# Preparation of the pair kernels reworked: larger steps staged in borrowed buffers, spread over the head and early units of chunk 0, with every chunk reading the split kernels back from DRAM

A Trainium2 kernel in raw Bass, reviewed for correctness before it was run.

## The reference

~~~python
import numpy as np
import jax
import jax.numpy as jnp
def _softmax(x, axis=-1):
    return jax.nn.softmax(x, axis=axis)
def _gelu(x):
    return jax.nn.gelu(x, approximate=True)
def _silu(x):
    return jax.nn.silu(x)
def _sigmoid(x):
    return jax.nn.sigmoid(x)
def _layernorm(x, axis=-1, eps=1e-05):
    m = jnp.mean(x, axis=axis, keepdims=True)
    v = jnp.var(x, axis=axis, keepdims=True)
    return (x - m) / jnp.sqrt(v + eps)
def _scatter_add(tgt, idx, src, axis=0):
    return tgt.at[idx].add(src)
def _segment_sum(src, seg, n):
    return jax.ops.segment_sum(src, seg, n)
kernel_name = 'mk_dlrm_tower_d1_rec_r8_52bc2c'
def setup_inputs(seed: int=0):
    np.random.seed(seed)
    _w = jnp.asarray
    def _rec_inputs():
        import jax
        import jax.numpy as jnp
        _tk = jax.random.key(seed)
        dense_ctx = jax.random.normal(jax.random.fold_in(_tk, 190), (2048, 16), jnp.float32)
        ids = jnp.stack([jax.random.randint(jax.random.fold_in(_tk, 200 + f), (2048,), 0, v, jnp.int32) for f, v in enumerate([1250, 1000, 125000, 1000, 125000, 1250, 12500, 125000, 1000, 1250, 1250, 12500, 12500, 1000, 1250, 12500, 12500, 1000, 1000, 12500, 12500, 1000, 12500, 1000, 1250, 1000, 1250, 1250, 1000, 1250, 1000, 1000])], axis=1)
        tbl_0 = 0.05 * jax.random.normal(jax.random.fold_in(_tk, 500 + 0), (1250, 64), jnp.float32)
        tbl_1 = 0.05 * jax.random.normal(jax.random.fold_in(_tk, 500 + 1), (1000, 64), jnp.float32)
        tbl_2 = 0.05 * jax.random.normal(jax.random.fold_in(_tk, 500 + 2), (125000, 64), jnp.float32)
        tbl_3 = 0.05 * jax.random.normal(jax.random.fold_in(_tk, 500 + 3), (1000, 64), jnp.float32)
        tbl_4 = 0.05 * jax.random.normal(jax.random.fold_in(_tk, 500 + 4), (125000, 64), jnp.float32)
        tbl_5 = 0.05 * jax.random.normal(jax.random.fold_in(_tk, 500 + 5), (1250, 64), jnp.float32)
        tbl_6 = 0.05 * jax.random.normal(jax.random.fold_in(_tk, 500 + 6), (12500, 64), jnp.float32)
        tbl_7 = 0.05 * jax.random.normal(jax.random.fold_in(_tk, 500 + 7), (125000, 64), jnp.float32)
        tbl_8 = 0.05 * jax.random.normal(jax.random.fold_in(_tk, 500 + 8), (1000, 64), jnp.float32)
        tbl_9 = 0.05 * jax.random.normal(jax.random.fold_in(_tk, 500 + 9), (1250, 64), jnp.float32)
        tbl_10 = 0.05 * jax.random.normal(jax.random.fold_in(_tk, 500 + 10), (1250, 64), jnp.float32)
        tbl_11 = 0.05 * jax.random.normal(jax.random.fold_in(_tk, 500 + 11), (12500, 64), jnp.float32)
        tbl_12 = 0.05 * jax.random.normal(jax.random.fold_in(_tk, 500 + 12), (12500, 64), jnp.float32)
        tbl_13 = 0.05 * jax.random.normal(jax.random.fold_in(_tk, 500 + 13), (1000, 64), jnp.float32)
        tbl_14 = 0.05 * jax.random.normal(jax.random.fold_in(_tk, 500 + 14), (1250, 64), jnp.float32)
        tbl_15 = 0.05 * jax.random.normal(jax.random.fold_in(_tk, 500 + 15), (12500, 64), jnp.float32)
        tbl_16 = 0.05 * jax.random.normal(jax.random.fold_in(_tk, 500 + 16), (12500, 64), jnp.float32)
        tbl_17 = 0.05 * jax.random.normal(jax.random.fold_in(_tk, 500 + 17), (1000, 64), jnp.float32)
        tbl_18 = 0.05 * jax.random.normal(jax.random.fold_in(_tk, 500 + 18), (1000, 64), jnp.float32)
        tbl_19 = 0.05 * jax.random.normal(jax.random.fold_in(_tk, 500 + 19), (12500, 64), jnp.float32)
        tbl_20 = 0.05 * jax.random.normal(jax.random.fold_in(_tk, 500 + 20), (12500, 64), jnp.float32)
        tbl_21 = 0.05 * jax.random.normal(jax.random.fold_in(_tk, 500 + 21), (1000, 64), jnp.float32)
        tbl_22 = 0.05 * jax.random.normal(jax.random.fold_in(_tk, 500 + 22), (12500, 64), jnp.float32)
        tbl_23 = 0.05 * jax.random.normal(jax.random.fold_in(_tk, 500 + 23), (1000, 64), jnp.float32)
        tbl_24 = 0.05 * jax.random.normal(jax.random.fold_in(_tk, 500 + 24), (1250, 64), jnp.float32)
        tbl_25 = 0.05 * jax.random.normal(jax.random.fold_in(_tk, 500 + 25), (1000, 64), jnp.float32)
        tbl_26 = 0.05 * jax.random.normal(jax.random.fold_in(_tk, 500 + 26), (1250, 64), jnp.float32)
        tbl_27 = 0.05 * jax.random.normal(jax.random.fold_in(_tk, 500 + 27), (1250, 64), jnp.float32)
        tbl_28 = 0.05 * jax.random.normal(jax.random.fold_in(_tk, 500 + 28), (1000, 64), jnp.float32)
        tbl_29 = 0.05 * jax.random.normal(jax.random.fold_in(_tk, 500 + 29), (1250, 64), jnp.float32)
        tbl_30 = 0.05 * jax.random.normal(jax.random.fold_in(_tk, 500 + 30), (1000, 64), jnp.float32)
        tbl_31 = 0.05 * jax.random.normal(jax.random.fold_in(_tk, 500 + 31), (1000, 64), jnp.float32)
        _rk = jax.random.fold_in(_tk, 7)
        W_top1 = 0.0428746 * jax.random.normal(jax.random.fold_in(_tk, 801), (544, 512), jnp.float32)
        W_top2 = 0.0441942 * jax.random.normal(jax.random.fold_in(_tk, 802), (512, 256), jnp.float32)
        W_top3 = 0.0625 * jax.random.normal(jax.random.fold_in(_tk, 803), (256, 1), jnp.float32)
        b_top1 = jnp.zeros((512,), jnp.float32)
        b_top2 = jnp.zeros((256,), jnp.float32)
        return (dense_ctx, ids, tbl_0, tbl_1, tbl_2, tbl_3, tbl_4, tbl_5, tbl_6, tbl_7, tbl_8, tbl_9, tbl_10, tbl_11, tbl_12, tbl_13, tbl_14, tbl_15, tbl_16, tbl_17, tbl_18, tbl_19, tbl_20, tbl_21, tbl_22, tbl_23, tbl_24, tbl_25, tbl_26, tbl_27, tbl_28, tbl_29, tbl_30, tbl_31, W_top1, b_top1, W_top2, b_top2, W_top3)
    dense_ctx, ids, tbl_0, tbl_1, tbl_2, tbl_3, tbl_4, tbl_5, tbl_6, tbl_7, tbl_8, tbl_9, tbl_10, tbl_11, tbl_12, tbl_13, tbl_14, tbl_15, tbl_16, tbl_17, tbl_18, tbl_19, tbl_20, tbl_21, tbl_22, tbl_23, tbl_24, tbl_25, tbl_26, tbl_27, tbl_28, tbl_29, tbl_30, tbl_31, W_top1, b_top1, W_top2, b_top2, W_top3 = _rec_inputs()
    def _L0_rec_setup():
        import jax, jax.numpy as jnp
        import numpy as np
        B, F, D = (512, 32, 64)
        II, JJ = np.triu_indices(F, k=1)
        P = II.shape[0]
        key = jax.random.key(seed)
        kx, kk = jax.random.split(key)
        x = jax.random.normal(kx, (B, F, D), dtype=jnp.float32)
        kernels = jax.random.normal(kk, (P, D, D), dtype=jnp.float32) * 0.001
        return {'x': x, 'kernels': kernels}
    _L0_rec_all = _L0_rec_setup()
    _L0_rec_in = {k: v for k, v in _L0_rec_all.items() if k in ('kernels',)}
    del _L0_rec_all
    return {'dense_ctx': dense_ctx, 'ids': ids, 'tbl_0': tbl_0, 'tbl_1': tbl_1, 'tbl_2': tbl_2, 'tbl_3': tbl_3, 'tbl_4': tbl_4, 'tbl_5': tbl_5, 'tbl_6': tbl_6, 'tbl_7': tbl_7, 'tbl_8': tbl_8, 'tbl_9': tbl_9, 'tbl_10': tbl_10, 'tbl_11': tbl_11, 'tbl_12': tbl_12, 'tbl_13': tbl_13, 'tbl_14': tbl_14, 'tbl_15': tbl_15, 'tbl_16': tbl_16, 'tbl_17': tbl_17, 'tbl_18': tbl_18, 'tbl_19': tbl_19, 'tbl_20': tbl_20, 'tbl_21': tbl_21, 'tbl_22': tbl_22, 'tbl_23': tbl_23, 'tbl_24': tbl_24, 'tbl_25': tbl_25, 'tbl_26': tbl_26, 'tbl_27': tbl_27, 'tbl_28': tbl_28, 'tbl_29': tbl_29, 'tbl_30': tbl_30, 'tbl_31': tbl_31, 'W_top1': W_top1, 'b_top1': b_top1, 'W_top2': W_top2, 'b_top2': b_top2, 'W_top3': W_top3, 'L0_rec_kernels': _L0_rec_in['kernels']}
def reference(dense_ctx, ids, tbl_0, tbl_1, tbl_2, tbl_3, tbl_4, tbl_5, tbl_6, tbl_7, tbl_8, tbl_9, tbl_10, tbl_11, tbl_12, tbl_13, tbl_14, tbl_15, tbl_16, tbl_17, tbl_18, tbl_19, tbl_20, tbl_21, tbl_22, tbl_23, tbl_24, tbl_25, tbl_26, tbl_27, tbl_28, tbl_29, tbl_30, tbl_31, W_top1, b_top1, W_top2, b_top2, W_top3, L0_rec_kernels):
    import jax
    import jax.numpy as jnp
    def _L0_rec_ref(x, kernels):
        import jax, jax.numpy as jnp
        import numpy as np
        B, F, D = (512, 32, 64)
        II, JJ = np.triu_indices(F, k=1)
        P = II.shape[0]
        z = jnp.sum(x, axis=-1)
        xi = x[:, II, :]
        xj = x[:, JJ, :]
        outer = jnp.einsum('bpd,pde,bpe->bp', xi, kernels, xj)
        return jnp.concatenate([z, outer], axis=1)
    e = jnp.stack([tbl_0[ids[:, 0]], tbl_1[ids[:, 1]], tbl_2[ids[:, 2]], tbl_3[ids[:, 3]], tbl_4[ids[:, 4]], tbl_5[ids[:, 5]], tbl_6[ids[:, 6]], tbl_7[ids[:, 7]], tbl_8[ids[:, 8]], tbl_9[ids[:, 9]], tbl_10[ids[:, 10]], tbl_11[ids[:, 11]], tbl_12[ids[:, 12]], tbl_13[ids[:, 13]], tbl_14[ids[:, 14]], tbl_15[ids[:, 15]], tbl_16[ids[:, 16]], tbl_17[ids[:, 17]], tbl_18[ids[:, 18]], tbl_19[ids[:, 19]], tbl_20[ids[:, 20]], tbl_21[ids[:, 21]], tbl_22[ids[:, 22]], tbl_23[ids[:, 23]], tbl_24[ids[:, 24]], tbl_25[ids[:, 25]], tbl_26[ids[:, 26]], tbl_27[ids[:, 27]], tbl_28[ids[:, 28]], tbl_29[ids[:, 29]], tbl_30[ids[:, 30]], tbl_31[ids[:, 31]]], axis=1)
    z = _L0_rec_ref(e, L0_rec_kernels)
    z = z.reshape(z.shape[0], -1)
    h = jnp.concatenate([z, dense_ctx], axis=1)
    h = jnp.maximum(h @ W_top1 + b_top1, 0.0)
    h = jnp.maximum(h @ W_top2 + b_top2, 0.0)
    y = h @ W_top3
    return y
_drawn_inputs = setup_inputs
def setup_inputs(seed=0):
    import zlib
    import numpy as np
    out = dict(_drawn_inputs(seed))
    spreads = {'b_top1': (0.0, 0.1), 'b_top2': (0.0, 0.1)}
    factors = {'L0_rec_kernels': 64.0}
    for name, (base, spread) in spreads.items():
        noise = np.random.default_rng([zlib.crc32(name.encode()), seed]).standard_normal(out[name].shape)
        drawn = base * np.exp(spread * noise) if base else spread * noise
        out[name] = jnp.asarray(drawn.astype(out[name].dtype))
    for name, factor in factors.items():
        out[name] = (out[name] * factor).astype(out[name].dtype)
    return out
~~~

## The kernel before

This version passed the check below.

~~~python
from contextlib import ExitStack
import concourse.bass as bass
from concourse import mybir
ALU = mybir.AluOpType
ACT = mybir.ActivationFunctionType
F32 = mybir.dt.float32
F32R = mybir.dt.float32r
I32 = mybir.dt.int32
P = 128
FEATURES = 32
D = 64
BATCH = 2048
DENSE = 16
H1 = 512
H2 = 256
CHUNK = 512
CHUNKS = BATCH // CHUNK
TILES = CHUNK // P
ROWS = FEATURES // 2
UNITS = [(m, a) for m in range(ROWS) for a in range(m + 1)]
NU = len(UNITS)
NB = NU // 2
LEFT = FEATURES - 1
KGROUPS = sum(2 * m + 1 for m in range(ROWS))
KBLOCK = 4
KBLOCKS = KGROUPS // KBLOCK
KCOLS = KBLOCK * P
KSLOTS = 4
GSLOTS = 4
XSLOTS = 4
TSLOTS = 3
PSLOTS = 4
ZGROUPS = 64
ZBANKS = -(-2 * NU // ZGROUPS)
Z_LAST_ROWS = 2 * (2 * NU % ZGROUPS) // 4
PAIR_PAD = 32
def unit_at(m, a):
    return m * (m + 1) // 2 + a
def k_groups(u):
    m, a = UNITS[u]
    return [m * m + 2 * a] if a == m else [m * m + 2 * a, m * m + 2 * a + 1]
K_LAST_UNIT = [next(u for u in range(NU) if KBLOCK * b + KBLOCK - 1 in k_groups(u)) for b in range(KBLOCKS)]
MLP_STEPS = ("h1 first", "h1 second", "h2", "y")
MLP_AT = {0: "h1 first", 2: "h1 second", 6: "h2", 9: "y"}
def chunk_order(first):
    order = [("turn", 0)] if first else [("turn", 0), ("turn", 1)]
    for u, (m, a) in enumerate(UNITS):
        if first:
            turn = m + 1 if a == max(0, m - 3) else ROWS
        else:
            turn = m + 2 if a == 0 else ROWS
            if u in MLP_AT:
                order.append(("mlp", MLP_AT[u]))
        if turn < ROWS:
            order.append(("turn", turn))
        order.append(("unit", u))
        if u % 2 == 1 and u >= 3:
            order.append(("sum", (u - 3) // 2))
    return order + [("sum", NB - 1), ("dense", 0)]
def psum_slots(first):
    users = [e for e in chunk_order(first) if e[0] in ("unit", "mlp")]
    return {e: (n % TSLOTS, users[n - TSLOTS] if n >= TSLOTS else None) for n, e in enumerate(users)}
K_SPLIT_AT = {}
for _b in range(KSLOTS, KBLOCKS):
    K_SPLIT_AT.setdefault(K_LAST_UNIT[_b - KSLOTS] + 1, []).append(_b)
def wait(eng, sem, c, per_chunk, n):
    if isinstance(c, int) and c * per_chunk + n <= 0:
        return
    eng.wait_ge(sem, c * per_chunk + n)
def program(nc, ids, dense, tables, kg, w1, w2, columns, y):
    ctx = ExitStack()
    with ctx:
        def sb(name, shape, dt=F32):
            return ctx.enter_context(nc.sbuf_tensor(name, shape, dt))
        def sem(name):
            return ctx.enter_context(nc.semaphore(name))
        x_hi = sb("x_hi", [P, LEFT, CHUNK], F32R)
        x_lo = sb("x_lo", [P, LEFT, CHUNK], F32R)
        x_pair = sb("x_pair", [P, XSLOTS, CHUNK])
        x_rows = sb("x_rows", [P, GSLOTS, TILES, 2 * D])
        k_ring = sb("k_ring", [P, KSLOTS, KCOLS], F32R)
        product = sb("product", [P, PSLOTS, 2, CHUNK])
        w1_sb = sb("w1_sb", [P, ZBANKS, H1])
        w2_sb = sb("w2_sb", [P, H1 // P, H2])
        columns_sb = sb("columns_sb", [P, H1 // P + 2 * (H2 // P)])
        b1_sb, b2_sb, w3_sb = columns_sb[:, 0:4], columns_sb[:, 4:6], columns_sb[:, 6:8]
        z_sb = sb("z_sb", [P, ZBANKS, CHUNK])
        h1_sb = sb("h1_sb", [P, H1 // P, CHUNK])
        h2_sb = sb("h2_sb", [P, H2 // P, CHUNK])
        ident = sb("ident", [P, P])
        selector = sb("selector", [P, 62])
        ids_sb = sb("ids_sb", [P, FEATURES * TILES], I32)
        dense_sb = sb("dense_sb", [P, TILES, PAIR_PAD])
        k_raw = h1_sb
        y_sb = h1_sb[0:1, 0, :]
        ps_t = ctx.enter_context(nc.psum_tensor("ps_t", [P, 2 * TSLOTS, CHUNK], F32))
        ps_z = ctx.enter_context(nc.psum_tensor("ps_z", [P, CHUNK], F32))
        ps_x = ctx.enter_context(nc.psum_tensor("ps_x", [P, CHUNK], F32))
        k_store = nc.dram_tensor("k_store", (P, KGROUPS * P), F32, kind="Internal").ap()
        weights_in = sem("weights_in")
        ones_set = sem("ones_set")
        consts_set = sem("consts_set")
        selector_set = sem("selector_set")
        ids_in = sem("ids_in")
        dense_in = sem("dense_in")
        gathered = [sem(f"gathered{s}") for s in range(GSLOTS)]
        may_gather = sem("may_gather")
        turned = sem("turned")
        hi_ready = sem("hi_ready")
        lo_ready = sem("lo_ready")
        x_ready = sem("x_ready")
        pair_ready = sem("pair_ready")
        k_raw_in = [sem(f"k_raw_in{s}") for s in range(KSLOTS)]
        k_hi_ready = sem("k_hi_ready")
        k_split = sem("k_split")
        k_stored = [sem(f"k_stored{s}") for s in range(KSLOTS)]
        k_loaded = [sem(f"k_loaded{s}") for s in range(KSLOTS)]
        t_ready = sem("t_ready")
        product_ready = sem("product_ready")
        sums_done = sem("sums_done")
        dense_free = sem("dense_free")
        z_copied = sem("z_copied")
        h1_summed = sem("h1_summed")
        h1_ready = sem("h1_ready")
        h2_summed = sem("h2_summed")
        h2_ready = sem("h2_ready")
        y_summed = sem("y_summed")
        y_ready = sem("y_ready")
        y_stored = sem("y_stored")
        WEIGHTS = 3 * 16
        block = ctx.enter_context(nc.Block())
        @block.sync
        def _(sp):
            for b in range(KBLOCKS + 2):
                if b < KBLOCKS:
                    if b >= KSLOTS:
                        sp.wait_ge(k_split, b - KSLOTS + 1)
                    for half in range(2):
                        sp.dma_start(k_raw[half * D:half * D + D, b % KSLOTS, :],
                                     kg[:, b * KCOLS:(b + 1) * KCOLS]).then_inc(k_raw_in[b % KSLOTS], 16)
                if b == 1:
                    sp.dma_start(w1_sb[:], w1.rearrange("(k p) n -> p k n", p=P)).then_inc(weights_in, 16)
                    sp.dma_start(w2_sb[:], w2.rearrange("(k p) n -> p k n", p=P)).then_inc(weights_in, 16)
                    sp.dma_start(columns_sb[:], columns).then_inc(weights_in, 16)
                if b >= 2:
                    o = b - 2
                    sp.wait_ge(k_split, o + 1)
                    sp.dma_start(k_store[:, o * KCOLS:(o + 1) * KCOLS],
                                 k_ring[:, o % KSLOTS, :].bitcast(F32)).then_inc(k_stored[o % KSLOTS], 16)
            for s in range(KSLOTS):
                sp.wait_ge(k_stored[s], 16 * (KBLOCKS // KSLOTS))
            with sp.Fori(1, CHUNKS) as c:
                for b in range(KBLOCKS):
                    if b < KSLOTS:
                        wait(sp, t_ready, c - 1, NU, K_LAST_UNIT[KBLOCKS + b - KSLOTS] + 1)
                    else:
                        wait(sp, t_ready, c, NU, K_LAST_UNIT[b - KSLOTS] + 1)
                    sp.dma_start(k_ring[:, b % KSLOTS, :].bitcast(F32),
                                 k_store[:, b * KCOLS:(b + 1) * KCOLS]).then_inc(k_loaded[b % KSLOTS], 16)
        @block.gpsimd
        def _(pool):
            nc.gpsimd.memset(ident[:], 1.0).then_inc(ones_set, 1)
            pool.wait_ge(ones_set, 1)
            nc.gpsimd.affine_select(out=ident[:], in_=ident[:], compare_op=ALU.is_equal, fill=0.0, base=0,
                                    pattern=[[-1, P]], channel_multiplier=1).then_inc(consts_set, 1)
            pool.wait_ge(consts_set, 1)
            with pool.Fori(0, CHUNKS) as c:
                pool.dma_start(ids_sb[:], ids[bass.ds(c * P, P), :]).then_inc(ids_in, 16)
                pool.wait_ge(ids_in, c * 16 + 16)
                pool.sem_inc(may_gather, 1)
                for m in range(ROWS):
                    if m >= GSLOTS:
                        pool.wait_ge(turned, c * ROWS + m - GSLOTS + 1)
                        pool.sem_inc(may_gather, 1)
                    for f in (2 * m, 2 * m + 1):
                        for t in range(TILES):
                            n = f * TILES + t
                            at = (f % 2) * D
                            nc.gpsimd.indirect_dma_start(
                                x_rows[:, m % GSLOTS, t, at:at + D], None, tables[f],
                                bass.IndirectOffsetOnAxis(ap=ids_sb[:, n:n + 1], axis=0),
                            ).then_inc(gathered[m % GSLOTS], 16)
                pool.wait_ge(dense_free, c + 1)
                pool.dma_start(dense_sb[:, :, Z_LAST_ROWS:Z_LAST_ROWS + DENSE],
                               dense[bass.ds(c * P, P), :].rearrange("p (t k) -> p t k", k=DENSE),
                               ).then_inc(dense_in, 16)
                pool.wait_ge(turned, c * ROWS + ROWS)
        def chunk_tensor(pe, c, first):
            slots = psum_slots(first)
            def turn(m):
                uses = ROWS // GSLOTS
                wait(pe, gathered[m % GSLOTS], c, 32 * TILES * uses, 32 * TILES * (m // GSLOTS + 1))
                wait(pe, pair_ready, c, ROWS, m)
                for t in range(TILES):
                    ins = pe.transpose(ps_x[:, t * P:(t + 1) * P], x_rows[:, m % GSLOTS, t, :], ident[:])
                ins.then_inc(turned, 1)
            def slot_free(user):
                slot, before = slots[user]
                if before is None:
                    wait(pe, product_ready, c, NU, 0)
                elif before[0] == "unit":
                    wait(pe, product_ready, c, NU, before[1] + 1)
                elif before[1] == "h1 first":
                    wait(pe, h1_ready, c, H1 // P, 2 - H1 // P)
                elif before[1] == "h1 second":
                    wait(pe, h1_ready, c, H1 // P, 0)
                elif before[1] == "h2":
                    wait(pe, h2_ready, c, H2 // P, 0)
                else:
                    wait(pe, y_ready, c, 1, 0)
                return slot
            def stage1(u):
                m, a = UNITS[u]
                slot = slot_free(("unit", u))
                if a == m:
                    wait(pe, x_ready, c, LEFT, 2 * m + 1)
                elif a == m - 1:
                    wait(pe, x_ready, c, LEFT, 2 * m)
                for g, k in enumerate(k_groups(u)):
                    b, at = divmod(k, KBLOCK)
                    if at == 0:
                        if first:
                            pe.wait_ge(k_split, b + 1)
                        else:
                            wait(pe, k_loaded[b % KSLOTS], c - 1, 16 * (KBLOCKS // KSLOTS),
                                 16 * (b // KSLOTS + 1))
                    weights = k_ring[:, b % KSLOTS, at * P:(at + 1) * P]
                    bank = ps_t[:, 2 * slot + g, :]
                    pe.matmul(bank, weights, x_hi[:, 2 * a + g, :], start=True, stop=False)
                    ins = pe.matmul(bank, weights, x_lo[:, 2 * a + g, :], start=False, stop=True)
                ins.then_inc(t_ready, 1)
            def stage2(n):
                wait(pe, product_ready, c, NU, 2 * n + 2)
                bank, at = divmod(4 * n, ZGROUPS)
                if at == 0:
                    wait(pe, z_copied, c, ZBANKS, bank)
                pair = at // 4
                for k in range(4):
                    u, g = 2 * n + k // 2, k % 2
                    m, a = UNITS[u]
                    moving = x_pair[:, m % XSLOTS, :] if a == m and g == 1 else product[:, u % PSLOTS, g, :]
                    ins = pe.matmul(ps_z[32 * k:32 * k + 32, :], selector[:, 30 - 2 * pair:62 - 2 * pair],
                                    moving, start=(pair == 0),
                                    stop=(pair == ZGROUPS // 4 - 1 or (n == NB - 1 and k > 0)))
                ins.then_inc(sums_done, 1)
            def add_dense():
                wait(pe, dense_in, c, 16, 16)
                for t in range(TILES):
                    ins = pe.matmul(ps_z[0:32, t * P:(t + 1) * P], dense_sb[:, t, :], ident[:],
                                    start=False, stop=(t == TILES - 1))
                ins.then_inc(dense_free, 1)
            for what, n in chunk_order(first):
                if what == "turn":
                    turn(n)
                elif what == "unit":
                    stage1(n)
                elif what == "sum":
                    stage2(n)
                elif what == "mlp":
                    mlp_tensor(pe, c - 1, n, slot_free((what, n)))
                else:
                    add_dense()
        def mlp_tensor(pe, c, step, slot):
            if step in ("h1 first", "h1 second"):
                for bank in range(2):
                    n = bank + 2 * (step == "h1 second")
                    for k in range(ZBANKS):
                        if n == 0:
                            wait(pe, z_copied, c, ZBANKS, k + 1)
                        ins = pe.matmul(ps_t[:, 2 * slot + bank, :], w1_sb[:, k, n * P:(n + 1) * P],
                                        z_sb[:, k, :], start=(k == 0), stop=(k == ZBANKS - 1))
                    ins.then_inc(h1_summed, 1)
            elif step == "h2":
                for n in range(H2 // P):
                    for k in range(H1 // P):
                        if n == 0:
                            wait(pe, h1_ready, c, H1 // P, k + 1)
                        ins = pe.matmul(ps_t[:, 2 * slot + n, :], w2_sb[:, k, n * P:(n + 1) * P],
                                        h1_sb[:, k, :], start=(k == 0), stop=(k == H1 // P - 1))
                    ins.then_inc(h2_summed, 1)
            else:
                for k in range(H2 // P):
                    wait(pe, h2_ready, c, H2 // P, k + 1)
                    ins = pe.matmul(ps_t[0:1, 2 * slot, :], w3_sb[:, k:k + 1], h2_sb[:, k, :],
                                    start=(k == 0), stop=(k == H2 // P - 1))
                ins.then_inc(y_summed, 1)
        @block.tensor
        def _(pe):
            pe.wait_ge(consts_set, 1)
            pe.wait_ge(selector_set, 3)
            chunk_tensor(pe, 0, True)
            pe.wait_ge(weights_in, WEIGHTS)
            with pe.Fori(1, CHUNKS) as c:
                chunk_tensor(pe, c, False)
            pe.wait_ge(product_ready, CHUNKS * NU)
            for slot, step in enumerate(MLP_STEPS):
                if slot >= TSLOTS:
                    pe.wait_ge(h1_ready, CHUNKS * (H1 // P))
                mlp_tensor(pe, CHUNKS - 1, step, slot % TSLOTS)
        def chunk_vector(dve, c, first):
            slots = psum_slots(first)
            def split_x(m):
                for f in range(2 * m, min(2 * m + 2, LEFT)):
                    lanes = slice((f % 2) * D, (f % 2) * D + D)
                    wait(dve, hi_ready, c, LEFT, f + 1)
                    dve.tensor_tensor(x_lo[lanes, f, :], x_pair[lanes, m % XSLOTS, :], x_hi[lanes, f, :],
                                      ALU.subtract).then_inc(lo_ready, 1)
            def split_k(b):
                dve.wait_ge(k_hi_ready, b + 1)
                dve.tensor_tensor(k_ring[D:P, b % KSLOTS, :], k_raw[D:P, b % KSLOTS, :],
                                  k_ring[D:P, b % KSLOTS, :], ALU.subtract).then_inc(k_split, 1)
            def multiply(u):
                m, a = UNITS[u]
                wait(dve, t_ready, c, NU, u + 1)
                if a == 0:
                    wait(dve, pair_ready, c, ROWS, m + 1)
                if u >= PSLOTS:
                    wait(dve, sums_done, c, NB, (u - PSLOTS) // 2 + 1)
                elif u == 0 and not first:
                    wait(dve, sums_done, c, NB, 0)
                slot = 2 * slots[("unit", u)][0]
                right = x_pair[:, m % XSLOTS, :]
                if a == m:
                    ins = dve.tensor_tensor(product[:, u % PSLOTS, 0, :], ps_t[:, slot, :], right, ALU.mult)
                else:
                    ins = dve.tensor_tensor(product[:, u % PSLOTS, :, :], ps_t[:, slot:slot + 2, :],
                                            x_pair[:, m % XSLOTS:m % XSLOTS + 1, :].to_broadcast([P, 2, CHUNK]),
                                            ALU.mult)
                ins.then_inc(product_ready, 1)
            if first:
                for b in range(KSLOTS):
                    split_k(b)
            turned_pairs = []
            for what, n in chunk_order(first):
                if what == "unit":
                    while turned_pairs and turned_pairs[0] <= UNITS[n][0]:
                        split_x(turned_pairs.pop(0))
                    multiply(n)
                if what in ("unit", "mlp"):
                    while turned_pairs:
                        split_x(turned_pairs.pop(0))
                if what == "turn":
                    turned_pairs.append(n)
                elif what == "unit" and first:
                    for b in K_SPLIT_AT.get(n, []):
                        split_k(b)
        @block.vector
        def _(dve):
            dve.memset(selector[:], 0.0).then_inc(selector_set, 1)
            dve.memset(dense_sb[:], 0.0).then_inc(dense_free, 1)
            dve.wait_ge(selector_set, 1)
            dve.memset(selector[0:D, 30:31], 1.0).then_inc(selector_set, 1)
            dve.memset(selector[D:P, 31:32], 1.0).then_inc(selector_set, 1)
            chunk_vector(dve, 0, True)
            with dve.Fori(1, CHUNKS) as c:
                chunk_vector(dve, c, False)
        def chunk_scalar(act, c, first):
            slots = psum_slots(first)
            def copy_x(m):
                wait(act, turned, c, ROWS, m + 1)
                if m >= XSLOTS:
                    last = unit_at(m - XSLOTS, m - XSLOTS)
                    wait(act, product_ready, c, NU, last + 1)
                    wait(act, sums_done, c, NB, last // 2 + 1)
                elif m == 0 and not first:
                    wait(act, product_ready, c, NU, 0)
                    wait(act, sums_done, c, NB, 0)
                pair = x_pair[:, m % XSLOTS, :]
                act.copy(pair, ps_x[:]).then_inc(pair_ready, 1)
                wait(act, pair_ready, c, ROWS, m + 1)
                features = range(2 * m, min(2 * m + 2, LEFT))
                own = [slice((f % 2) * D, (f % 2) * D + D) for f in features]
                other = [slice((1 - f % 2) * D, (1 - f % 2) * D + D) for f in features]
                for f, lanes in zip(features, own):
                    act.copy(x_hi[lanes, f, :], pair[lanes, :]).then_inc(hi_ready, 1)
                for f, lanes, far in zip(features, own, other):
                    act.copy(x_hi[far, f, :], pair[lanes, :])
                for f, lanes, far in zip(features, own, other):
                    wait(act, lo_ready, c, LEFT, f + 1)
                    act.copy(x_lo[far, f, :], x_lo[lanes, f, :]).then_inc(x_ready, 1)
            def round_k(b):
                wait(act, k_raw_in[b % KSLOTS], 0, 0, 32 * (b // KSLOTS + 1))
                if b >= KSLOTS:
                    act.wait_ge(t_ready, K_LAST_UNIT[b - KSLOTS] + 1)
                    act.wait_ge(k_stored[b % KSLOTS], 16 * (b // KSLOTS))
                act.copy(k_ring[:, b % KSLOTS, :], k_raw[:, b % KSLOTS, :]).then_inc(k_hi_ready, 1)
            def copy_z(k):
                if k < ZBANKS - 1:
                    wait(act, sums_done, c, NB, (k + 1) * ZGROUPS // 4)
                else:
                    wait(act, dense_free, c, 1, 2)
                act.copy(z_sb[:, k, :], ps_z[:]).then_inc(z_copied, 1)
            if first:
                for b in range(KSLOTS):
                    round_k(b)
            for what, n in chunk_order(first):
                if what == "turn":
                    copy_x(n)
                elif what == "unit" and first:
                    for b in K_SPLIT_AT.get(n, []):
                        round_k(b)
                elif what == "sum" and (n + 1) % (ZGROUPS // 4) == 0:
                    copy_z((n + 1) // (ZGROUPS // 4) - 1)
                elif what == "mlp":
                    mlp_scalar(act, c - 1, n, slots[(what, n)][0])
                elif what == "dense":
                    copy_z(ZBANKS - 1)
                    if not first:
                        wait(act, y_stored, c, 16, 0)
        def mlp_scalar(act, c, step, slot):
            if step in ("h1 first", "h1 second"):
                for bank in range(2):
                    n = bank + 2 * (step == "h1 second")
                    wait(act, h1_summed, c, H1 // P, n + 1)
                    act.activation(h1_sb[:, n, :], ps_t[:, 2 * slot + bank, :], ACT.Relu,
                                   bias=b1_sb[:, n:n + 1]).then_inc(h1_ready, 1)
            elif step == "h2":
                for n in range(H2 // P):
                    wait(act, h2_summed, c, H2 // P, n + 1)
                    act.activation(h2_sb[:, n, :], ps_t[:, 2 * slot + n, :], ACT.Relu,
                                   bias=b2_sb[:, n:n + 1]).then_inc(h2_ready, 1)
            else:
                wait(act, y_summed, c, 1, 1)
                act.copy(y_sb, ps_t[0:1, 2 * slot, :]).then_inc(y_ready, 1)
                wait(act, y_ready, c, 1, 1)
                act.dma_start(y[:, bass.ds(c * CHUNK, CHUNK)], y_sb).then_inc(y_stored, 16)
        @block.scalar
        def _(act):
            chunk_scalar(act, 0, True)
            act.wait_ge(weights_in, WEIGHTS)
            with act.Fori(1, CHUNKS) as c:
                chunk_scalar(act, c, False)
            for slot, step in enumerate(MLP_STEPS):
                mlp_scalar(act, CHUNKS - 1, step, slot % TSLOTS)
            act.wait_ge(y_stored, 16 * CHUNKS)
def pair_index(i, j):
    return i * (FEATURES - 1) - i * (i - 1) // 2 + j - i - 1
def kernel(**inputs):
    import numpy as np
    import concourse.bacc as bacc
    from concourse.bass_utils import run_bass_kernel_spmd
    k = np.asarray(inputs["L0_rec_kernels"])
    kg = np.zeros((D, KGROUPS, 2, D), k.dtype)
    w1 = np.asarray(inputs["W_top1"])
    w1_rows = np.zeros((ZBANKS * P, H1), w1.dtype)
    for u, (m, a) in enumerate(UNITS):
        for g in range(2):
            n = 2 * u + g
            row = (n // ZGROUPS) * P + (n % 4) * 32 + 2 * ((n % ZGROUPS) // 4)
            for half in range(2):
                i, j = 2 * a + g, 2 * m + half
                if a == m and g == 1:
                    w1_rows[row + half] = w1[j]
                elif i < j:
                    kg[:, k_groups(u)[g], half] = k[pair_index(i, j)]
                    w1_rows[row + half] = w1[FEATURES + pair_index(i, j)]
    dense_row = (ZBANKS - 1) * P + Z_LAST_ROWS
    w1_rows[dense_row:dense_row + DENSE] = w1[-DENSE:]
    ids = np.asarray(inputs["ids"]).reshape(CHUNKS, TILES, P, FEATURES).transpose(0, 2, 3, 1)
    dense = np.asarray(inputs["dense_ctx"]).reshape(CHUNKS, TILES, P, DENSE).transpose(0, 2, 1, 3)
    columns = np.concatenate([np.asarray(inputs[n]).reshape(-1, P) for n in ("b_top1", "b_top2", "W_top3")]).T
    arrays = {
        "ids": np.ascontiguousarray(ids).reshape(CHUNKS * P, FEATURES * TILES),
        "dense": np.ascontiguousarray(dense).reshape(CHUNKS * P, TILES * DENSE),
        "kg": kg.reshape(D, KGROUPS * P),
        "w1": w1_rows,
        "w2": np.asarray(inputs["W_top2"]),
        "columns": np.ascontiguousarray(columns),
    }
    for f in range(FEATURES):
        arrays[f"tbl_{f}"] = np.asarray(inputs[f"tbl_{f}"])
    nc = bacc.Bacc("TRN2", target_bir_lowering=False, num_devices=1)
    ap = {n: nc.dram_tensor(n, v.shape, mybir.dt.from_np(v.dtype), kind="ExternalInput").ap()
          for n, v in arrays.items()}
    y = nc.dram_tensor("y", (1, BATCH), F32, kind="ExternalOutput").ap()
    program(nc, ap["ids"], ap["dense"], [ap[f"tbl_{f}"] for f in range(FEATURES)], ap["kg"],
            ap["w1"], ap["w2"], ap["columns"], y)
    result = run_bass_kernel_spmd(nc, [arrays], core_ids=[0])
    return result.results[0]["y"].reshape(BATCH, 1)
~~~

## The change

The high/low split of the pair kernels used to run in 64 small blocks inside `k_ring`, tied to the consumption of chunk 0. The new version does it in 16 steps of four blocks, using all 128 partitions, staged in parts of `z_sb` and `x_hi` that chunk 0 does not need yet. ScalarE loads, rounds and stores, VectorE subtracts, and SyncE refills `k_ring` from `k_store` in the same way for every chunk. Three steps run ahead of the chunk and one more goes with each of the first thirteen units, so preparation should finish early and overlap with the first products.

~~~diff
--- before.py
+++ after.py
@@ -59,11 +59,17 @@
     return order + [("sum", NB - 1), ("dense", 0)]
 def psum_slots(first):
     users = [e for e in chunk_order(first) if e[0] in ("unit", "mlp")]
     return {e: (n % TSLOTS, users[n - TSLOTS] if n >= TSLOTS else None) for n, e in enumerate(users)}
-K_SPLIT_AT = {}
-for _b in range(KSLOTS, KBLOCKS):
-    K_SPLIT_AT.setdefault(K_LAST_UNIT[_b - KSLOTS] + 1, []).append(_b)
+PREP_BLOCKS = 4
+PREP_STEPS = KBLOCKS // PREP_BLOCKS
+PREP_COLS = PREP_BLOCKS * KCOLS // 2
+PREP_HEAD = 3
+PREP_FEATURE = LEFT - 8
+def prep_steps(n, what):
+    if what == "head":
+        return range(PREP_HEAD)
+    return [PREP_HEAD + n] if what == "unit" and PREP_HEAD + n < PREP_STEPS else []
 def wait(eng, sem, c, per_chunk, n):
     if isinstance(c, int) and c * per_chunk + n <= 0:
         return
     eng.wait_ge(sem, c * per_chunk + n)
@@ -90,9 +96,11 @@
         ident = sb("ident", [P, P])
         selector = sb("selector", [P, 62])
         ids_sb = sb("ids_sb", [P, FEATURES * TILES], I32)
         dense_sb = sb("dense_sb", [P, TILES, PAIR_PAD])
-        k_raw = h1_sb
+        k_raw = z_sb[:, 0:4, :].rearrange("p (s h) n -> p s (h n)", s=2)
+        k_hi = x_hi[:, PREP_FEATURE:PREP_FEATURE + 4, :].rearrange("p (s h) n -> p s (h n)", s=2)
+        k_lo = x_hi[:, PREP_FEATURE + 4:PREP_FEATURE + 8, :].rearrange("p (s h) n -> p s (h n)", s=2)
         y_sb = h1_sb[0:1, 0, :]
         ps_t = ctx.enter_context(nc.psum_tensor("ps_t", [P, 2 * TSLOTS, CHUNK], F32))
         ps_z = ctx.enter_context(nc.psum_tensor("ps_z", [P, CHUNK], F32))
         ps_x = ctx.enter_context(nc.psum_tensor("ps_x", [P, CHUNK], F32))
@@ -109,12 +117,12 @@
         hi_ready = sem("hi_ready")
         lo_ready = sem("lo_ready")
         x_ready = sem("x_ready")
         pair_ready = sem("pair_ready")
-        k_raw_in = [sem(f"k_raw_in{s}") for s in range(KSLOTS)]
+        k_raw_in = [sem(f"k_raw_in{s}") for s in range(2)]
         k_hi_ready = sem("k_hi_ready")
         k_split = sem("k_split")
-        k_stored = [sem(f"k_stored{s}") for s in range(KSLOTS)]
+        k_stored = [sem(f"k_stored{s}") for s in range(2)]
         k_loaded = [sem(f"k_loaded{s}") for s in range(KSLOTS)]
         t_ready = sem("t_ready")
         product_ready = sem("product_ready")
         sums_done = sem("sums_done")
@@ -127,37 +135,29 @@
         y_summed = sem("y_summed")
         y_ready = sem("y_ready")
         y_stored = sem("y_stored")
         WEIGHTS = 3 * 16
+        STORES = 4 * 16
         block = ctx.enter_context(nc.Block())
         @block.sync
         def _(sp):
-            for b in range(KBLOCKS + 2):
-                if b < KBLOCKS:
-                    if b >= KSLOTS:
-                        sp.wait_ge(k_split, b - KSLOTS + 1)
-                    for half in range(2):
-                        sp.dma_start(k_raw[half * D:half * D + D, b % KSLOTS, :],
-                                     kg[:, b * KCOLS:(b + 1) * KCOLS]).then_inc(k_raw_in[b % KSLOTS], 16)
-                if b == 1:
-                    sp.dma_start(w1_sb[:], w1.rearrange("(k p) n -> p k n", p=P)).then_inc(weights_in, 16)
-                    sp.dma_start(w2_sb[:], w2.rearrange("(k p) n -> p k n", p=P)).then_inc(weights_in, 16)
-                    sp.dma_start(columns_sb[:], columns).then_inc(weights_in, 16)
-                if b >= 2:
-                    o = b - 2
-                    sp.wait_ge(k_split, o + 1)
-                    sp.dma_start(k_store[:, o * KCOLS:(o + 1) * KCOLS],
-                                 k_ring[:, o % KSLOTS, :].bitcast(F32)).then_inc(k_stored[o % KSLOTS], 16)
-            for s in range(KSLOTS):
-                sp.wait_ge(k_stored[s], 16 * (KBLOCKS // KSLOTS))
+            sp.dma_start(w1_sb[:], w1.rearrange("(k p) n -> p k n", p=P)).then_inc(weights_in, 16)
+            sp.dma_start(w2_sb[:], w2.rearrange("(k p) n -> p k n", p=P)).then_inc(weights_in, 16)
+            sp.dma_start(columns_sb[:], columns).then_inc(weights_in, 16)
+            def load_k(c, b):
+                if b >= KSLOTS:
+                    wait(sp, t_ready, c, NU, K_LAST_UNIT[b - KSLOTS] + 1)
+                elif not isinstance(c, int):
+                    wait(sp, t_ready, c - 1, NU, K_LAST_UNIT[KBLOCKS + b - KSLOTS] + 1)
+                sp.dma_start(k_ring[:, b % KSLOTS, :].bitcast(F32),
+                             k_store[:, b * KCOLS:(b + 1) * KCOLS]).then_inc(k_loaded[b % KSLOTS], 16)
+            for b in range(KBLOCKS):
+                s = b // PREP_BLOCKS
+                sp.wait_ge(k_stored[s % 2], STORES * (s // 2 + 1))
+                load_k(0, b)
             with sp.Fori(1, CHUNKS) as c:
                 for b in range(KBLOCKS):
-                    if b < KSLOTS:
-                        wait(sp, t_ready, c - 1, NU, K_LAST_UNIT[KBLOCKS + b - KSLOTS] + 1)
-                    else:
-                        wait(sp, t_ready, c, NU, K_LAST_UNIT[b - KSLOTS] + 1)
-                    sp.dma_start(k_ring[:, b % KSLOTS, :].bitcast(F32),
-                                 k_store[:, b * KCOLS:(b + 1) * KCOLS]).then_inc(k_loaded[b % KSLOTS], 16)
+                    load_k(c, b)
         @block.gpsimd
         def _(pool):
             nc.gpsimd.memset(ident[:], 1.0).then_inc(ones_set, 1)
             pool.wait_ge(ones_set, 1)
@@ -218,13 +218,10 @@
                     wait(pe, x_ready, c, LEFT, 2 * m)
                 for g, k in enumerate(k_groups(u)):
                     b, at = divmod(k, KBLOCK)
                     if at == 0:
-                        if first:
-                            pe.wait_ge(k_split, b + 1)
-                        else:
-                            wait(pe, k_loaded[b % KSLOTS], c - 1, 16 * (KBLOCKS // KSLOTS),
-                                 16 * (b // KSLOTS + 1))
+                        wait(pe, k_loaded[b % KSLOTS], c, 16 * (KBLOCKS // KSLOTS),
+                             16 * (b // KSLOTS + 1))
                     weights = k_ring[:, b % KSLOTS, at * P:(at + 1) * P]
                     bank = ps_t[:, 2 * slot + g, :]
                     pe.matmul(bank, weights, x_hi[:, 2 * a + g, :], start=True, stop=False)
                     ins = pe.matmul(bank, weights, x_lo[:, 2 * a + g, :], start=False, stop=True)
@@ -304,12 +301,12 @@
                     lanes = slice((f % 2) * D, (f % 2) * D + D)
                     wait(dve, hi_ready, c, LEFT, f + 1)
                     dve.tensor_tensor(x_lo[lanes, f, :], x_pair[lanes, m % XSLOTS, :], x_hi[lanes, f, :],
                                       ALU.subtract).then_inc(lo_ready, 1)
-            def split_k(b):
-                dve.wait_ge(k_hi_ready, b + 1)
-                dve.tensor_tensor(k_ring[D:P, b % KSLOTS, :], k_raw[D:P, b % KSLOTS, :],
-                                  k_ring[D:P, b % KSLOTS, :], ALU.subtract).then_inc(k_split, 1)
+            def split_k(s):
+                dve.wait_ge(k_hi_ready, s + 1)
+                dve.tensor_tensor(k_lo[:, s % 2, :], k_raw[:, s % 2, :], k_hi[:, s % 2, :],
+                                  ALU.subtract).then_inc(k_split, 1)
             def multiply(u):
                 m, a = UNITS[u]
                 wait(dve, t_ready, c, NU, u + 1)
                 if a == 0:
@@ -326,13 +323,13 @@
                     ins = dve.tensor_tensor(product[:, u % PSLOTS, :, :], ps_t[:, slot:slot + 2, :],
                                             x_pair[:, m % XSLOTS:m % XSLOTS + 1, :].to_broadcast([P, 2, CHUNK]),
                                             ALU.mult)
                 ins.then_inc(product_ready, 1)
-            if first:
-                for b in range(KSLOTS):
-                    split_k(b)
             turned_pairs = []
-            for what, n in chunk_order(first):
+            for what, n in [("head", 0)] + chunk_order(first):
+                if first:
+                    for s in prep_steps(n, what):
+                        split_k(s)
                 if what == "unit":
                     while turned_pairs and turned_pairs[0] <= UNITS[n][0]:
                         split_x(turned_pairs.pop(0))
                     multiply(n)
@@ -340,11 +337,8 @@
                     while turned_pairs:
                         split_x(turned_pairs.pop(0))
                 if what == "turn":
                     turned_pairs.append(n)
-                elif what == "unit" and first:
-                    for b in K_SPLIT_AT.get(n, []):
-                        split_k(b)
         @block.vector
         def _(dve):
             dve.memset(selector[:], 0.0).then_inc(selector_set, 1)
             dve.memset(dense_sb[:], 0.0).then_inc(dense_free, 1)
@@ -357,8 +351,11 @@
         def chunk_scalar(act, c, first):
             slots = psum_slots(first)
             def copy_x(m):
                 wait(act, turned, c, ROWS, m + 1)
+                if first and m == PREP_FEATURE // 2:
+                    for s in range(2):
+                        act.wait_ge(k_stored[s], STORES * (PREP_STEPS // 2))
                 if m >= XSLOTS:
                     last = unit_at(m - XSLOTS, m - XSLOTS)
                     wait(act, product_ready, c, NU, last + 1)
                     wait(act, sums_done, c, NB, last // 2 + 1)
@@ -377,29 +374,49 @@
                     act.copy(x_hi[far, f, :], pair[lanes, :])
                 for f, lanes, far in zip(features, own, other):
                     wait(act, lo_ready, c, LEFT, f + 1)
                     act.copy(x_lo[far, f, :], x_lo[lanes, f, :]).then_inc(x_ready, 1)
-            def round_k(b):
-                wait(act, k_raw_in[b % KSLOTS], 0, 0, 32 * (b // KSLOTS + 1))
-                if b >= KSLOTS:
-                    act.wait_ge(t_ready, K_LAST_UNIT[b - KSLOTS] + 1)
-                    act.wait_ge(k_stored[b % KSLOTS], 16 * (b // KSLOTS))
-                act.copy(k_ring[:, b % KSLOTS, :], k_raw[:, b % KSLOTS, :]).then_inc(k_hi_ready, 1)
+            def load_raw_k(s):
+                if s >= 2:
+                    act.wait_ge(k_split, s - 1)
+                for half in range(2):
+                    at = (2 * s + half) * PREP_COLS
+                    act.dma_start(k_raw[half * D:half * D + D, s % 2, :],
+                                  kg[:, at:at + PREP_COLS]).then_inc(k_raw_in[s % 2], 16)
+            def store_k(s):
+                act.wait_ge(k_split, s + 1)
+                for half in range(2):
+                    at = (2 * s + half) * PREP_COLS
+                    for row, part in ((0, k_hi), (D, k_lo)):
+                        act.dma_start(k_store[row:row + D, at:at + PREP_COLS],
+                                      part[half * D:half * D + D, s % 2, :].bitcast(F32),
+                                      ).then_inc(k_stored[s % 2], 16)
+            def round_k(s):
+                act.wait_ge(k_raw_in[s % 2], 32 * (s // 2 + 1))
+                if s >= 2:
+                    act.wait_ge(k_stored[s % 2], STORES * (s // 2))
+                act.copy(k_hi[:, s % 2, :], k_raw[:, s % 2, :]).then_inc(k_hi_ready, 1)
+                if s >= 1:
+                    store_k(s - 1)
+                if s + 1 < PREP_STEPS and s >= 1:
+                    load_raw_k(s + 1)
+                if s == PREP_STEPS - 1:
+                    store_k(s)
             def copy_z(k):
                 if k < ZBANKS - 1:
                     wait(act, sums_done, c, NB, (k + 1) * ZGROUPS // 4)
                 else:
                     wait(act, dense_free, c, 1, 2)
                 act.copy(z_sb[:, k, :], ps_z[:]).then_inc(z_copied, 1)
             if first:
-                for b in range(KSLOTS):
-                    round_k(b)
-            for what, n in chunk_order(first):
+                load_raw_k(0)
+                load_raw_k(1)
+            for what, n in [("head", 0)] + chunk_order(first):
+                if first:
+                    for s in prep_steps(n, what):
+                        round_k(s)
                 if what == "turn":
                     copy_x(n)
-                elif what == "unit" and first:
-                    for b in K_SPLIT_AT.get(n, []):
-                        round_k(b)
                 elif what == "sum" and (n + 1) % (ZGROUPS // 4) == 0:
                     copy_z((n + 1) // (ZGROUPS // 4) - 1)
                 elif what == "mlp":
                     mlp_scalar(act, c - 1, n, slots[(what, n)][0])
~~~

## The check

The check is the build for the chip, then a run in the instruction-level simulator with its race detector on. The run must end, and the outputs must be finite and agree with the reference within bounds. The ways it can end:

A. it passes
B. a data race: two accesses to the same memory (SBUF, PSUM or DRAM) that nothing orders, a PSUM bank conflict among them
C. a semaphore race: a wait that different increments can meet, or an increment or clear that is not ordered with a wait and can change what the wait sees
D. deadlock or hang: instructions wait on each other for ever, whether the build finds the cycle, the simulator stops, or the run times out
E. NaN or inf turns up in an output or on the way
F. wrong values: finite, but they differ from the reference by more than the check allows
G. a read of memory that was never written or still holds another tile's data, or an access out of bounds
H. the build refuses the kernel: no space, an operand or instruction that the hardware rules do not allow, or a check of the builder such as low-precision accumulation
I. the chip stops the program with an error

## The review, before the run

**Sizes.** NU = 136, KBLOCKS = 64, PREP_STEPS = 16, PREP_COLS = 1024, PREP_FEATURE = 23. Step s covers columns 2048s to 2048s+2047, which are blocks 4s to 4s+3. This matches `s = b // PREP_BLOCKS` in SyncE. High parts go to rows 0–63 and low parts to rows 64–127, the layout `k_ring` had before.

**k_raw in z_sb banks 0–3.** `load_raw_k(s)` waits `k_split >= s - 1`, so step s-2 has been both rounded and subtracted. The first `copy_z` comes at sum 15. Before that, `store_k(15)` has waited `k_split >= 16`. Safe.

**k_hi and k_lo in x_hi features 23–30.** `round_k(s)` waits for the stores of step s-2, and VectorE's write of `k_lo` follows through `k_hi_ready`. The first turn to touch feature 23 is m = 11, where `copy_x` waits for both `k_stored` at 64 * 8 = 512. Eight steps of 64 give exactly that. Safe.

**Semaphore counts.** `k_raw_in` gains 32 per step and is awaited at 32 * (s // 2 + 1). `k_stored` gains 64 per step, and a slot's next stores start only after ScalarE has seen the previous ones land. `k_loaded` now gains 256 per slot in every chunk, chunk 0 included, and the wait uses `c` instead of `c - 1`. These agree.

**k_ring reuse.** `load_k` waits for `t_ready` of the last unit that used the slot. In chunk 0 the first four blocks need no such wait. Safe.

**Operand rules and numerics.** The split is still a rounded copy and a subtraction into float32r. Both SBUF inputs of `split_k` start at partition 0. The rearranged views are contiguous. No objection.

**Order of the streams on ScalarE and VectorE.** This place deserves the least trust, because both engines now place preparation by the same list but have different work around it.

ScalarE, chunk 0:
- Head: `round_k(0)`, `round_k(1)`, `round_k(2)`. `k_hi_ready` reaches 3.
- `("turn", 0)`: `copy_x(0)`. After the `x_hi` copies it runs `wait(act, lo_ready, c, LEFT, f + 1)`, which is `lo_ready >= 1`.
- `("turn", 1)`: `copy_x(1)`.
- `("unit", 0)`: `round_k(3)`, which would take `k_hi_ready` to 4.

VectorE, chunk 0:
- Head: `split_k(0)`, `split_k(1)`, `split_k(2)`.
- `("turn", 0)` and `("turn", 1)` only append to `turned_pairs`.
- `("unit", 0)`: the new block at the top of the loop runs first. `prep_steps(0, "unit")` is `[3]`, so `split_k(3)` runs `dve.wait_ge(k_hi_ready, 4)`.
- Only after that does it reach `split_x(0)`, the sole source of the first `lo_ready` increment.

ScalarE therefore stands in `copy_x(0)` at `lo_ready >= 1` with the value 0, and VectorE stands in `split_k(3)` at `k_hi_ready >= 4` with the value 3. Each needs an instruction that the other has queued behind its wait. The engines run their streams in order and nothing else increments either semaphore, so the cycle is closed.

The old code escaped this because `split_k` for a unit came after that unit's `split_x` calls and `multiply`, and the head steps matched on both engines. Here VectorE defers `split_x` from the turn to the next unit, while ScalarE needs its result inside the turn.

TensorE then waits for `x_ready` at unit 0. SyncE loads blocks 0–3 and stops at block 4 on `t_ready`. GpSimd stops at `turned`.

**Anything earlier.** Up to that point the accesses are mainly the three head steps, the loads of blocks 0–3, the first gathers and turns, and the weight loads. All of them are ordered as above, so no race should be reported first.

Chances: A 2%, B 2%, C 1%, D 92%, E 0.5%, F 0.5%, G 0.5%, H 1%, I 0.5%.

Forecast: D.

## The result

The version deadlocked.

~~~text
DeadlockException: Deadlock detected!
simulate(): machine quiescent with 17 timeline(s) still parked — deadlock:
  core 0 I-3926: parked on SemWait { wait: SyncWait { sync_type: semaphore, id: 118, ant_name: Some("k_hi_ready"), wait_mode: sem_ge_imm, wait_value: Some(4), wait_reg: None }, receive_overhead_ns: 7 }
  core 0 I-3928: parked on DeviceAcquire { device: Engine { engine: DVE, component: WAIT_STAGE }, role: OTHER, parts: DeviceParts { mask: 65535, mode: 0 } }
  core 0 I-3930: parked on DeviceAcquire { device: Engine { engine: DVE, component: WAIT_STAGE }, role: OTHER, parts: DeviceParts { mask: 65535, mode: 0 } }
  core 0 I-3932: parked on DeviceAcquire { device: Engine { engine: DVE, component: WAIT_STAGE }, role: OTHER, parts: DeviceParts { mask: 65535, mode: 0 } }
  core 0 I-5466: parked on SemWait { wait: SyncWait { sync_type: semaphore, id: 113, ant_name: Some("lo_ready"), wait_mode: sem_ge_imm, wait_value: Some(1), wait_reg: None }, receive_overhead_ns: 8 }
  core 0 I-5468: parked on DeviceAcquire { device: Engine { engine: Activation, component: WAIT_STAGE }, role: OTHER, parts: DeviceParts { mask: 65535, mode: 0 } }
  core 0 I-5470: parked on DeviceAcquire { device: Engine { engine: Activation, component: WAIT_STAGE }, role: OTHER, parts: DeviceParts { mask: 65535, mode: 0 } }
  core 0 I-5472: parked on DeviceAcquire { device: Engine { engine: Activation, component: WAIT_STAGE }, role: OTHER, parts: DeviceParts { mask: 65535, mode: 0 } }
  core 0 I-5473: parked on DeviceAcquire { device: Engine { engine: Activation, component: WAIT_STAGE }, role: OTHER, parts: DeviceParts { mask: 65535, mode: 0 } }
  core 0 I-5474: parked on DeviceAcquire { device: Engine { engine: Activation, component: WAIT_STAGE }, role: OTHER, parts: DeviceParts { mask: 65535, mode: 0 } }
  core 0 I-5475: parked on DeviceAcquire { device: Engine { engine: Activation, component: WAIT_STAGE }, role: OTHER, parts: DeviceParts { mask: 65535, mode: 0 } }
  core 0 I-5477: parked on DeviceAcquire { device: Engine { engine: Activation, component: WAIT_STAGE }, role: OTHER, parts: DeviceParts { mask: 65535, mode: 0 } }
  core 0 I-5479: parked on DeviceAcquire { device: Engine { engine: Activation, component: WAIT_STAGE }, role: OTHER, parts: DeviceParts { mask: 65535, mode: 0 } }
  core 0 I-65: parked on SemWait { wait: SyncWait { sync_type: semaphore, id: 126, ant_name: Some("t_ready"), wait_mode: sem_ge_imm, wait_value: Some(3), wait_reg: None }, receive_overhead_ns: 0 }
[cut]
~~~

## The repair

A later version passed the same check. Against the failing version:

~~~diff
--- before.py
+++ after.py
@@ -326,9 +326,6 @@
                 ins.then_inc(product_ready, 1)
             turned_pairs = []
             for what, n in [("head", 0)] + chunk_order(first):
-                if first:
-                    for s in prep_steps(n, what):
-                        split_k(s)
                 if what == "unit":
                     while turned_pairs and turned_pairs[0] <= UNITS[n][0]:
                         split_x(turned_pairs.pop(0))
@@ -338,6 +335,9 @@
                         split_x(turned_pairs.pop(0))
                 if what == "turn":
                     turned_pairs.append(n)
+                if first:
+                    for s in prep_steps(n, what):
+                        split_k(s)
         @block.vector
         def _(dve):
             dve.memset(selector[:], 0.0).then_inc(selector_set, 1)
~~~

## Which parts matter

Each of these was run through the same check:

- only the part of the repair at lines 329 to 331 (from `if first:`) of the failing version: deadlocked, as before
- only the part of the repair at lines 341 to 341 (from `@block.vector`) of the failing version: failed with a data race ("RaceCondition: Single-core race (core 0) / WRITE(x_hi) without proper synchronization with prior op WRITE(x_hi) which is DVE instruction #7, but this WRITE is only synchronized with DVE instructions through #5. / Prior Instruction I-3924 : DVE TensorTensor wait:S[k_hi_ready]>=3 out=[dt.float32r@x_hi_set+13824:[[15872, 128], [1, 1024]]] in=[dt.float32@z_sb_set:[[2560, 128], [1, 1024]], dt.float32r@x_hi_set+11776:[[15872, 128], [1, 1024]]] op=AluOpType.subtract  update:S[k_split]++1")

## Why

**The lines.** In `chunk_vector` the new block stands at the top of the loop body, ahead of the work of the unit:

- `for s in prep_steps(n, what):` / `split_k(s)`
- `if what == "unit":` / `split_x(turned_pairs.pop(0))` / `multiply(n)`

On VectorE a `("turn", m)` entry only runs `turned_pairs.append(n)`. The real work of the turn, `split_x(m)`, is put off to the next unit (after chunk 0, to the next unit or MLP entry). On ScalarE the same entry runs the whole of `copy_x(m)`, which waits inside itself for the result of `split_x(m)`.

**Code order in chunk 0.** The list on both engines begins head, `("turn", 0)`, `("turn", 1)`, `("unit", 0)`.

ScalarE:
1. Head: `round_k(0)` to `round_k(2)`. `k_hi_ready` is 3.
2. `("turn", 0)`: `copy_x(0)` reaches `wait(act, lo_ready, c, LEFT, f + 1)`, which is `lo_ready >= 1`.
3. Only after `copy_x(0)` and `copy_x(1)`, at `("unit", 0)`: `round_k(3)`, which would raise `k_hi_ready` to 4.

VectorE:
1. Head: `split_k(0)` to `split_k(2)`.
2. Both turns: only appended.
3. `("unit", 0)`: `prep_steps` gives `[3]`, so `split_k(3)` runs `dve.wait_ge(k_hi_ready, s + 1)`, which is `k_hi_ready >= 4`.
4. Only after that: `split_x(0)`, which holds the first `lo_ready` increment.

VectorE's wait stands ahead of the `split_x(0)` that ScalarE needs. ScalarE's wait stands ahead of the `round_k(3)` that VectorE needs. No other line increments either semaphore.

**The message.** It shows `k_hi_ready` with `wait_value: Some(4)`, with instructions queued behind at the DVE wait stage, and `lo_ready` with `wait_value: Some(1)`, with instructions queued behind at the Activation wait stage. The wait for `t_ready` at 3 is a consequence. Block 4 reuses the slot of block 0, whose groups 0 to 3 end with unit 2, so `load_k(0, 4)` needs `t_ready >= 3`, and no unit has run. The list is cut, so the places where TensorE and GpSimd stand are not shown.

**The repair.** It moves the block to the end of the loop body. At unit 0 VectorE then runs `split_x(0)`, `multiply(0)`, `split_x(1)` and only then `split_k(3)`. The first and third release `copy_x(0)` and `copy_x(1)`, so ScalarE reaches `round_k(3)`. This gives both engines the same order of turn work before preparation. It is a cure: the cycle is gone, and the repaired version passed.

**The parts.** Neither half works alone, because the repair is a move.

- The part at 329 to 331 leaves no call of `split_k`. By the code, `k_split` stays 0 and ScalarE stops earlier, in `round_k(1)`, where `store_k(0)` waits `k_split >= 1`. That run deadlocked, but its list of waits is not printed, so this place is read from the code.
- The part at 341 runs each step twice. The race message names the VectorE write with `wait:S[k_hi_ready]>=3`, which is `split_k(2)`, into `x_hi` at 13824 = 27 * 512, slot 0 of `k_lo`. The later write fits a second `split_k(0)`, which uses the same slot and waits for nothing that covers `split_k(2)`; the message does not print that instruction. This variant also keeps `split_k(3)` ahead of `split_x(0)`. Whether it would have deadlocked without the race is not run.

The staging buffers, the store counts, `load_k` and the `k_loaded` wait are unchanged by the repair and have no part in the fault.

## On a chip

Yes: the same program would be expected to hang, because the two waits can never be met whatever the timing. This rests on the code and on the Trainium skill, whose page "PSUM — Partial Sum Buffer" says that ScalarE and VectorE queues are strict FIFO and whose page "Debugging Trainium Hangs" names unsatisfiable semaphore waits as a cause of hangs; it was not run on a chip.

## The review in hindsight

The review was right, and its forecast matches the message to the number: `k_hi_ready >= 4` on VectorE and `lo_ready >= 1` on ScalarE.

The deciding step was to write out both engines' streams for the same list and notice that a turn means different things on them: "VectorE defers `split_x` from the turn to the next unit, while ScalarE needs its result inside the turn." From there the position of the block at the top of the loop closes the cycle.

It also said that SyncE "stops at block 4 on `t_ready`", and the tool shows that wait at 3. Its account of why the old code escaped, that `split_k` came after the unit's `split_x` calls and `multiply`, is the order that the repair restores. The counts it cleared, such as 64 * 8 = 512 for `k_stored`, needed no change in the repair.

## What to carry to other kernels

When work is inserted into two engines' streams from one shared list, write out both streams and check every wait against what stands ahead of its increment on the other engine. A list entry that one engine executes at once and another defers does not order the two, so a block's place inside the loop body matters as much as the entry that triggers it. Matching semaphore totals do not show this: here every count agreed and the order alone made the cycle.
